# A change to a kernel

A Trainium2 kernel in raw Bass. Each change is traced through the code before it is run; then its result is given, and at the end why.

## The inputs

From the reference program:

~~~python
kernel_name = 'mk_xattn_ffn_d2_seqx_r4_6bf1f6'
~~~

The reference program's inputs, by name, type and shape:

~~~text
x: float32 [16, 128, 512]
ctx_2048: float32 [16, 128, 512]
L0_xattn_Wi: float32 [1536, 16]
L0_xattn_bi: float32 [16]
L0_xattn_Wf: float32 [1536, 16]
L0_xattn_bf: float32 [16]
L0_xattn_ln_scale: float32 [512]
L0_ffn_rms_weight: float32 [512]
L0_ffn_router_w: float32 [512, 8]
L0_ffn_w_gate: float32 [8, 512, 256]
L0_ffn_w_up: float32 [8, 512, 256]
L0_ffn_w_down: float32 [8, 256, 512]
L0_ffn_sw_gate: float32 [512, 256]
L0_ffn_sw_up: float32 [512, 256]
L0_ffn_sw_down: float32 [256, 512]
L1_xattn_q_w: float32 [512, 2048]
L1_xattn_q_b: float32 [2048]
L1_xattn_k_w: float32 [512, 2048]
L1_xattn_k_b: float32 [2048]
L1_xattn_v_w: float32 [512, 2048]
L1_xattn_v_b: float32 [2048]
L1_xattn_ki_w: float32 [512, 2048]
L1_xattn_ki_b: float32 [2048]
L1_xattn_vi_w: float32 [512, 2048]
L1_xattn_vi_b: float32 [2048]
L1_xattn_o_w: float32 [2048, 512]
L1_xattn_o_b: float32 [512]
L1_xattn_nq_s: float32 [2048]
L1_xattn_nkt_s: float32 [2048]
L1_xattn_nki_s: float32 [2048]
L1_ffn_weight: float32 [512, 512]
L1_ffn_bias: float32 [512]
~~~

## The kernel

This version passes the check below. Parts that the changes do not touch are left out, as marked.

~~~python
from contextlib import ExitStack
import numpy as np
import concourse.bass as bass
from concourse import mybir
F32 = mybir.dt.float32
F32R = mybir.dt.float32r
BF16 = mybir.dt.bfloat16
U32 = mybir.dt.uint32
ALU = mybir.AluOpType
ACT = mybir.ActivationFunctionType
AX = mybir.AxisListType.X
P = 128
B, S, D = 16, 128, 512
# ... lines 14 to 16 left out
G = B // GB
# ... lines 18 to 22 left out
H1, DH1 = 16, 128
INNER = H1 * DH1
# ... lines 25 to 38 left out
        self.eng, self.sem, self.base, self.done, self.i, self.per = eng, sem, 0, 0, 0, 0
# ... lines 40 to 48 left out
class Phase:
# ... lines 50 to 66 left out
    def sem(self, name):
        self.sems.append(self.nc.alloc_semaphore(name=f"{self.name}_{name}"))
        return self.sems[-1]
    def hold(self, eng, sem):
        eng.sem_inc(sem, 1)
# ... lines 72 to 79 left out
class RowStats:
# ... lines 81 to 96 left out
    def root(self, act):
        act.wait_ge(self.aggregated, 1)
        self.nc.scalar.activation(self.K.rstd[:], self.K.mv[:, :, 1], ACT.Sqrt, bias=self.K.eps5[:, 0:1]
# ... lines 100 to 118 left out
def values_and_gates(nc, K, M, A, E1, x_split, lead, trail, a, v_dram, tail_dram, split_dram, xn_dram, ct_dram, g_dram):
    with Phase(nc, "values") as ph:
        sb, sem = ph.sb, ph.sem
        QUADS = H1 // 4
        FOURS = [(q, g) for q in range(QUADS) for g in range(G) if (q, g) not in DEFERRED + [TAIL] + LAST_LATE]
        OF = [(q, g * GB + b) for q, g in FOURS for b in range(GB)]
        UNITS = len(OF)
        OPENS = [OF.index((q, 0)) for q in range(QUADS)] + [UNITS]
# ... lines 127 to 129 left out
        GATES = [18 + (UNITS - 13 - 18) // 3 * g for g in range(G)]
        TURN = len(FOURS) % 2
        assert (len(FOURS) - 1 + TURN) % 2
        A.last_four = FOURS[-1]
        stage = [A.kT[:].rearrange("p c n -> p (c n)").rearrange("p (b d) -> p b d", b=GB), A.ctx[:]]
        xn = stage[0]
        raw = A.gmax[:, 2:4, :].rearrange("p k n -> p (k n)").rearrange("p (c n) -> p c n", c=C)
# ... lines 137 to 139 left out
        out = [sb("out", [P, 4, GB, DH1]), A.out]
# ... lines 141 to 145 left out
        bias = sb("bias", [64, 1])
# ... lines 147 to 160 left out
        turned, lead_done, trail_done, plain_done = sem("turned"), sem("lead_done"), sem("trail_done"), sem("plain_done")
        wl_done, wt_done = sem("wl_done"), sem("wt_done")
        product, even_done, odd_done = sem("product"), sem("even_done"), sem("odd_done")
# ... lines 164 to 174 left out
        ps = K.ps
# ... lines 176 to 178 left out
        def _(sp):
# ... lines 180 to 203 left out
            sp.dma_start(bias[0:H0, :], a["L0_xattn_bi"].rearrange("(h a) -> h a", a=1)).then_inc(gates_loaded, 16)
            sp.dma_start(bias[32:32 + H0, :], a["L0_xattn_bf"].rearrange("(h a) -> h a", a=1)).then_inc(gates_loaded, 16)
# ... lines 206 to 214 left out
            for u in range(UNITS):
# ... lines 216 to 222 left out
                if u % 4 == 2 and u >= 6 and u < 6 + 4 * G:
                    g = (u - 6) // 4
                    sp.wait_ge(trail_done, (g + 1) * C)
# ... lines 226 to 268 left out
        def _(pool):
            own = Own(pool, own_pool)
            nc.gpsimd.memset(w_gate[:], 0.0)
            nc.gpsimd.memset(bias[:], 0.0).then_inc(cleared, 1)
# ... lines 273 to 276 left out
            for q in range(1, QUADS):
                pool.wait_ge(raw_loaded, 16 * q)
                if q > 1:
                    pool.wait_ge(product, OPENS[q - 1])
# ... lines 281 to 292 left out
        def _(act):
# ... lines 294 to 297 left out
            def turn_plain(t):
# ... lines 299 to 301 left out
                act.wait_ge(trail_done, t + 1)
# ... lines 303 to 312 left out
            for u in range(UNITS):
                if u + C < G * C:
                    turn_lead(u + C)
                if u % 2 == 0:
                    room(act, u)
                    act.wait_ge(product, u + 1)
# ... lines 319 to 328 left out
                for g in range(G):
# ... lines 330 to 341 left out
                    if at == 5:
# ... lines 343 to 356 left out
                        nc.scalar.activation(fa, fa, ACT.Ln, bias=1.0).then_inc(sp_done, 1)
# ... lines 358 to 368 left out
        def _(dve):
            own = Own(dve, own_dve)
            def turn_trail(t):
                g, c = divmod(t, C)
                dve.wait_ge(lead_done, t + 1)
                nc.vector.tensor_tensor(trail[:, c, g * N:(g + 1) * N], ps[:, bank(t), :],
                                        lead[:, c, g * N:(g + 1) * N].bitcast(F32), ALU.subtract).then_inc(trail_done, 1)
# ... lines 376 to 393 left out
            def open_gates(g):
# ... lines 395 to 397 left out
                nc.vector.scalar_tensor_tensor(irow[:], ps[0:32, 6, :], bias[0:32, :], part[0:32, :], ALU.add, ALU.add)
                nc.vector.scalar_tensor_tensor(part[32:64, :], ps[32:64, 6, :], bias[32:64, :], part[32:64, :], ALU.add,
# ... lines 400 to 421 left out
            for u in range(UNITS):
                if u + C < G * C:
                    turn_trail(u + C)
                if u % 2 == 1:
                    room(dve, u)
                    dve.wait_ge(product, u + 1)
# ... lines 428 to 461 left out
        def _(pe):
            def turn(t):
# ... lines 464 to 466 left out
                if t >= C:
                    last = t - C if t < C + 2 else t - 2
                    pe.wait_ge(trail_done, last + 1)
# ... lines 470 to 474 left out
            def unit(u):
# ... lines 476 to 478 left out
                if q == 0 and b % GB == 0:
                    pe.wait_ge(trail_done, (b // GB + 1) * C)
# ... lines 481 to 486 left out
                ins.then_inc(product, 1)
            def turn_x(g, c):
# ... lines 489 to 494 left out
                else:
                    pe.wait_ge(trail_done, G * C)
# ... lines 497 to 531 left out
            for u in range(UNITS):
# ... lines 533 to 548 left out
        ins = three_passes(nc, ps[:, TAIL_BANKS[b], :], split[:, 1, 0, c, rows], split[:, 1, 1, c, rows], tail_w[:, 0, c],
                           tail_w[:, 1, c], c == 0, c == C - 1)
    return ins
def heads_and_keys(nc, K, M, A, E1, tail_dram, tail_w, tail_v, ctx_dram, ln_scale, xn_dram, ct_dram, g_dram, split_dram, w_dram, b_dram, k_dram, v_dram, rk):
    PER = H0
# ... lines 554 to 559 left out
    UNITS = PER * G
    with Phase(nc, "heads") as ph:
        sb, sem = ph.sb, ph.sem
# ... lines 563 to 572 left out
        raw = sb("raw", [P, 2, C, 2 * P])
# ... lines 574 to 592 left out
        product, key_done, ksq_done, total_blank, total_done = (
            sem("product"), sem("key_done"), sem("ksq_done"), sem("total_blank"), sem("total_done"))
# ... lines 595 to 597 left out
        def after(g, n):
            if n < PER:
                return g, n
            return ((g + 1) % G if isinstance(g, int) else within(nc, (g + 1) & (G - 1), G - 1)), n - PER
        def half(g):
            return g % 2 if isinstance(g, int) else within(nc, g & 1, 1)
        def raw_heads(g):
            return hraw[:, bass.ds(half(g), 1)].rearrange("p a b h e -> p (a b h) e")
        def lagging(g, n, step):
            q, m = divmod(n, PER)
            if not isinstance(g, int) or 0 <= (g + q) * PER + m < UNITS:
# ... lines 609 to 623 left out
        def from_unit(g, m, least):
            return not isinstance(g, int) or unit_number(g, m) >= least
# ... lines 626 to 629 left out
        EARLY = (G - 1) * GB
        block = ph.block()
        ps = K.ps
        @block.sync
        def _(sp):
# ... lines 635 to 666 left out
            def body(g, first, last=False):
                for n in range(PER):
# ... lines 669 to 691 left out
                    if n == LAG:
                        if not first:
                            sp.wait_ge(product, g * PER)
# ... lines 695 to 699 left out
                    if n == LAG and last:
# ... lines 701 to 705 left out
                        sp.dma_start(E1.wcol[:], E1.rms.rearrange("(c p) -> p c", p=P), allow_slow_non_contiguous=True
                                     ).then_inc(E1.small_loaded, 16)
                        sp.dma_start(E1.rw[:], E1.router.rearrange("(c p) e -> p c e", p=P)).then_inc(E1.small_loaded, 16)
# ... lines 709 to 715 left out
            for m in range(PER - LAG + 1, PER):
                if unit_number(G - 1, m) + 3 < UNITS:
# ... lines 718 to 720 left out
            sp.wait_ge(masked, UNITS + AHEAD)
            sp.wait_ge(dec_done, UNITS + 2)
# ... lines 723 to 731 left out
            sp.wait_ge(E1.small_loaded, 32)
            for k in range(2):
                sp.wait_ge(raw_loaded[k], 16 * (UNITS // 4))
# ... lines 735 to 740 left out
        def _(pool):
            pool.sem_inc(norm_done, FIRST)
            pool.sem_inc(res_done, FIRST)
# ... lines 744 to 751 left out
            def value(g, count, b):
                if b == (2 if count == 0 and isinstance(g, int) else 0):
                    pool.wait_ge(loaded_ctx, (count + 1) * GB * 16)
                    if not isinstance(g, int) or g > 1:
# ... lines 756 to 816 left out
            pool.wait_ge(product, (G - 1) * PER)
# ... lines 818 to 831 left out
        def _(act):
            nc.scalar.activation(K.scrap[:], K.ones[:, 0:1], ACT.Exp)
            def exp(g, n, first):
# ... lines 835 to 839 left out
                for b in range(GB):
                    ins = nc.scalar.activation(dec[:, n % 2, b], gmax[:, h // 2 % 4, h % 2 * N + b * S:h % 2 * N + (b + 1) * S],
                                               ACT.Exp, scale=-1.0,
                                               bias=M.nat[:, 0, bass.ds(g1, 1), b, h:h + 1].rearrange("p a h -> p (a h)"))
                ins.then_inc(dec_done, 1)
            def pair(g, k):
                act.wait_ge(pv, g * PER + 2 * k + 2)
                if k == 0 and not (isinstance(g, int) and g == 0):
# ... lines 848 to 863 left out
            def deviation(g):
                act.wait_ge(var_done, g + 1)
                nc.scalar.activation(small[:, 4], small[:, 3], ACT.Sqrt, bias=K.eps6[:, 0:1]).then_inc(std_done, 1)
            def weight_lead(g, m):
                act.wait_ge(raw_loaded[m // 2 % 2], (g * (PER // 4) + m // 4 + 1) * 16)
                if from_unit(g, m, 2):
                    act.wait_ge(product, unit_number(g, m) - 1)
# ... lines 871 to 873 left out
            def keep_key(g, m):
                u = unit_number(g, m)
                if isinstance(g, int) and u == 0:
                    act.wait_ge(kbias_loaded, 16)
                act.wait_ge(product, u + 1)
# ... lines 879 to 881 left out
                nc.scalar.activation(key[:, m % 2, :], ps[:, 6 + m % 2, :], ACT.Identity, bias=kbias[:, m:m + 1]
# ... lines 883 to 886 left out
                nc.scalar.activation(ksq[:, m % 2, :], ps[:, 6 + m % 2, :], ACT.Square, bias=kbias[:, m:m + 1]
# ... lines 888 to 916 left out
            for m in range(PER - LAG, PER + 1):
# ... lines 918 to 923 left out
                if m == PER - LAG + 6:
                    deviation(last)
                    act.wait_ge(early_agg, 1)
                    nc.scalar.activation(K.rstd[:, 0:EARLY], K.mv[:, 0:EARLY, 1], ACT.Sqrt, bias=K.eps5[:, 0:1]
                                         ).then_inc(early_root, 1)
                if m == PER:
                    act.wait_ge(early_ms, 1)
                    nc.scalar.activation(msq[:], msq[:], ACT.Sqrt, bias=K.eps6[:, 0:1]).then_inc(early_rms, 1)
            def keep_tail(b):
                act.wait_ge(tail_product, b + 1)
                if b == 0:
                    act.wait_ge(wt_done, UNITS)
# ... lines 936 to 939 left out
            nc.scalar.activation(rk[:], ps[:, 2, 0:B], ACT.Sqrt, scale=1.0 / INNER, bias=K.eps6[:, 0:1]).then_inc(rk_done, 1)
            keep_tail(1)
            act.wait_ge(late_agg, 1)
            nc.scalar.activation(K.rstd[:, EARLY:], K.mv[:, EARLY:, 1], ACT.Sqrt, bias=K.eps5[:, 0:1]).then_inc(late_root, 1)
# ... lines 944 to 947 left out
            for k in range(2):
                act.wait_ge(key_stored[k], 16 * (UNITS // 2))
# ... lines 950 to 1079 left out
        def _(pe):
# ... lines 1081 to 1106 left out
            def keys(g, m):
                u = unit_number(g, m)
                if m == 0:
                    pe.wait_ge(split_loaded, (g + 1) * 2 * C * 16)
                pe.wait_ge(wt_done, u + 1)
                if from_unit(g, m, 2):
                    pe.wait_ge(ksq_done, u - 1)
                part = lambda k, c: split[:, bass.ds(half(g), 1), k, c, :].rearrange("p a n -> p (a n)")
                for c in range(C):
                    ins = three_passes(nc, ps[:, 6 + m % 2, :], wl[:, m % 2, c, :], wt[:, m % 2, c, :], part(0, c),
                                       part(1, c), c == 0, c == C - 1)
                ins.then_inc(product, 1)
            def body(g, first):
                for n in range(PER):
                    keys_at(g, n, 0, keys, first)
# ... lines 1122 to 1128 left out
            for m in range(PER - LAG, PER):
                keys(G - 1, m)
# ... lines 1131 to 1133 left out
            pe.wait_ge(total_done, UNITS)
# ... lines 1135 to 1140 left out
def mlstm(nc, K, E1, x_split, a, tail_dram, tail_w, tail_v, v_dram, split_dram, ct_dram, k_dram, rk):
    xn_dram = nc.dram_tensor("xn_turned", [C, P, T], F32).ap()
    g_dram = nc.dram_tensor("running_max", [H0 * T], F32).ap()
    with Phase(nc, "mlstm") as ph:
        M, A = Gates(), Ahead()
        M.nat = ph.sb("nat", [P, 2, G, GB, H0])
        A.ctx, A.kT = ph.sb("ctx", [P, GB, D]), ph.sb("kT", [P, C, N])
        A.q, A.gmax = ph.sb("q", [P, 2, N]), ph.sb("gmax", [P, 4, 2 * N])
        A.out = E1.raw[:, 0:4 * GB * DH1].rearrange("p (k b d) -> p k b d", k=4, b=GB)
        A.v_stored = ph.sem("v_stored")
        A.loaded_ctx = ph.sem("loaded_ctx")
        A.g_ring = [ph.sem(f"g_ring{k}") for k in range(4)]
        A.q_ring = [ph.sem(f"q_ring{k}") for k in range(2)]
        A.kT_ring = [ph.sem(f"kT_ring{c}") for c in range(C)]
# ... lines 1155 to 1160 left out
    sb, sem = ph.sb, ph.sem
# ... lines 1162 to 1166 left out
    both = sb("both", [P, B, E])
# ... lines 1168 to 1170 left out
    before = sb("before", [P, P])
# ... lines 1172 to 1205 left out
        own = Own(dve, own_dve)
# ... lines 1207 to 1266 left out
def first_ffn_operands(outer, inner, a):
    E1 = FirstFfn()
    E1.raw, E1.raw_loaded = outer.sb("raw", [P, SHARED]), outer.sem("raw_loaded")
# ... lines 1270 to 1274 left out
    E1.loaded, E1.small_loaded = inner.sem("loaded"), inner.sem("small_loaded")
# ... lines 1276 to 1278 left out
def turned_and_shared(nc, K, R, E1, tail_w, tail_v, v_dram, lead, trail, normal, logits, rows_dram, gate_up_dram, rk, rk_dram):
    UP, DOWN = C * F, 2 * C * F
    GU = C * 2 * F
    EARLY = (G - 1) * GB
    with Phase(nc, "shared") as ph:
        sb, sem = ph.sb, ph.sem
# ... lines 1285 to 1299 left out
        staged, turned, lead_done, trail_done = sem("staged"), sem("turned"), sem("lead_done"), sem("trail_done")
# ... lines 1301 to 1305 left out
        ps = K.ps
# ... lines 1307 to 1340 left out
        def _(act):
            act.wait_ge(ms_done, 1)
            nc.scalar.activation(square[:], square[:], ACT.Sqrt, bias=K.eps6[:, 0:1]).then_inc(rms_done, 1)
            act.wait_ge(E1.small_loaded, 32)
            nc.scalar.activation(rw[:, :, 0, :], E1.rw[:], ACT.Copy).then_inc(rw_lead, 1)
            def turned_rows(g, at):
                for c in chunks(g)[at]:
                    bank = ps[:, 4 * (g % 2) + c, :]
                    act.wait_ge(turned, through(g, c))
                    nc.scalar.activation(lead[:, c, g * N:(g + 1) * N], bank, ACT.Identity, scale=E1.wcol[:, c:c + 1]
# ... lines 1351 to 1354 left out
            def keep_logits(g):
                act.wait_ge(tail_stored, 16)
                act.wait_ge(upright, g + 1)
                nc.scalar.activation(logits[:, g * GB:(g + 1) * GB, :],
                                     logit_bank(g)[:, 0:GB * E].rearrange("p (b e) -> p b e", b=GB),
                                     ACT.Identity).then_inc(logit_done, 1)
# ... lines 1361 to 1377 left out
        def _(dve):
            own = Own(dve, own_late)
            late = slice(EARLY, B)
            own(nc.vector.reciprocal(K.rstd[:, late], K.rstd[:, late]))
            own(nc.vector.tensor_tensor(square[:], K.mv[:, late, 1], K.rstd[:, late], ALU.mult))
            nc.vector.tensor_tensor(square[:], square[:], K.rstd[:, late], ALU.mult).then_inc(ms_done, 1)
# ... lines 1384 to 1393 left out
            own(nc.vector.tensor_tensor(E1.scale[:, late], K.rstd[:, late], square[:], ALU.mult))
            stage_rows(1)
            nc.vector.tensor_tensor(fold[:], K.ident[0:2 * E, 0:E], K.ident[0:2 * E, E:2 * E], ALU.add).then_inc(fold_done, 1)
            dve.wait_ge(E1.small_loaded, 32)
            dve.wait_ge(rw_lead, 1)
            nc.vector.tensor_tensor(rw[:, :, 1, :], E1.rw[:], rw[:, :, 0, :].bitcast(F32), ALU.subtract).then_inc(rw_trail, 1)
            for g in range(G):
                for c in chunks(g):
                    cols = slice(g * N, (g + 1) * N)
                    dve.wait_ge(lead_done, through(g, c))
                    nc.vector.scalar_tensor_tensor(trail[:, c, cols], ps[:, 4 * (g % 2) + c, :], E1.wcol[:, c:c + 1],
                                                   lead[:, c, cols].bitcast(F32), ALU.mult, ALU.subtract
                                                   ).then_inc(trail_done, 1)
# ... lines 1407 to 1428 left out
        def _(act):
            for k in range(2):
                cols = slice(k * D, (k + 1) * D)
                act.wait_ge(trail_done, G * C)
# ... lines 1433 to 1469 left out
        def _(pe):
            def turn_rows(g, at):
                pe.wait_ge(staged, g + 1)
                for c in chunks(g)[at]:
                    if g >= 2:
                        pe.wait_ge(trail_done, through(g - 2, c))
# ... lines 1476 to 1481 left out
            def route(g):
                if g == 0:
                    pe.wait_ge(rw_trail, 1)
                for k, c in enumerate(chunks(g)):
                    cols, w = slice(g * N, (g + 1) * N), rw[:, c].rearrange("p k e -> p (k e)")
                    pe.wait_ge(trail_done, through(g, c))
# ... lines 1488 to 1530 left out
            pe.wait_ge(E1.small_loaded, 32)
# ... lines 1532 to 1543 left out
            pe.wait_ge(trail_done, G * C)
# ... lines 1545 to 1549 left out
def routed_experts(nc, K, R, E1, rows_dram, hid_dram, y_dram, weights, parked, parked_raw, ct_dram, v_w):
# ... lines 1551 to 1556 left out
    with Phase(nc, "routed") as ph:
        sb, sem = ph.sb, ph.sem
# ... lines 1559 to 1564 left out
        raw = [E1.raw[:, 0:GU], sb("raw", [P, GU])[:]]
# ... lines 1566 to 1586 left out
        turned, lead_done, trail_done = sem("turned"), sem("lead_done"), sem("trail_done")
# ... lines 1588 to 1595 left out
        ps = K.ps
# ... lines 1597 to 1603 left out
        def counts(t, least):
            return not isinstance(t[0], int) or number(t) >= least
# ... lines 1606 to 1623 left out
        def from_tile(t, least):
            return not isinstance(t[0], int) or tile_of(t) >= least
# ... lines 1626 to 1716 left out
        def _(act):
# ... lines 1718 to 1793 left out
            def second_slot(t):
# ... lines 1795 to 1797 left out
                if isinstance(t[0], int) and t == (0, 5):
# ... lines 1799 to 1810 left out
        def _(dve):
# ... lines 1812 to 1823 left out
            def trail_of(t):
# ... lines 1825 to 1829 left out
                ins.then_inc(trail_done, 1)
# ... lines 1831 to 1852 left out
            dve.sem_inc(ready, FIRST)
# ... lines 1854 to 1885 left out
        def _(pe):
            def expert_of(t):
                return pe.value_load(R.expert[0:1, bass.ds(number(t), 1)], min_val=0, max_val=E - 1)
            def turn_rows(t):
                n, par = number(t), t[1] % 2
                pe.wait_ge(h_loaded[par], pair(t) * 16 + 16)
                if counts(t, 2):
                    pe.wait_ge(trail_done, n - 1)
# ... lines 1894 to 1896 left out
            def gate_up(t, e):
                n, par = number(t), t[1] % 2
                pe.wait_ge(ready, e + 1)
                pe.wait_ge(trail_done, n + 1)
# ... lines 1901 to 1962 left out
def queries(nc, K, R, A, L, parked, wo, q_ahead, y_dram, w_dram, b_dram, q_dram, v_dram, rstd, tern_w, tern_dram):
    W2 = 2 * P
    FIRST_HEADS = 8
    EARLY = FIRST_HEADS // 2
    HEADS_RING = 3
    RING = 4
    with Phase(nc, "queries") as ph:
        sb, sem = ph.sb, ph.sem
# ... lines 1971 to 1976 left out
        head = sb("head", [P, HEADS_RING, N])
# ... lines 1978 to 1981 left out
        raw = [sb("raw", [P, C, W2])[:], A.rkb[:].rearrange("p k n -> p (k n)").rearrange("p (c n) -> p c n", c=C)]
        wl = sb("wl", [P, EARLY, C, W2], F32R)
        bias = sb("bias", [P, H1])
# ... lines 1985 to 1987 left out
        raw_loaded, bias_loaded = [sem("raw_loaded0"), sem("raw_loaded1")], sem("bias_loaded")
# ... lines 1989 to 1992 left out
        turned, lead_done, trail_done = sem("turned"), sem("lead_done"), sem("trail_done")
        wl_done, wt_done, product, head_done, sq_done, total_done = (
            sem("wl_done"), sem("wt_done"), sem("product"), sem("head_done"), sem("sq_done"), sem("total_done"))
        q_stored = [sem(f"q_stored{k}") for k in range(HEADS_RING)]
        tern_loaded, abs_done, tern_sum, scaled, edged, low_done, tern_done, tern_turned, tern_copied, tern_stored = (
            sem("tern_loaded"), sem("abs_done"), sem("tern_sum"), sem("scaled"), sem("edged"), sem("low_done"),
# ... lines 1999 to 2011 stand in the diff
        def trail(g, c):
            return rows_split[:, g, 1, c, :]
        UNITS = [(h, g) for g in range(G) for h in range(FIRST_HEADS)]
        UNITS += [(h, g) for h in range(FIRST_HEADS, H1 - 4) for g in range(G)]
        UNITS += [(h, g) for g in range(G) for h in range(H1 - 4, H1)]
        SUMMED = {len(UNITS) - 4 * (G - 1 - g) + 2: g for g in range(G - 1)}
        PAIRS = H1 // 2
        CUTS = {}
        for g in range(G - 1):
            through = max(u for u, (h, of) in enumerate(UNITS) if of == g) + 1
            CUTS[through], CUTS[through + 1] = (4 * g, 4 * g + 1), (4 * g + 2, 4 * g + 3)
        LAST = [max(u for u, (h, g) in enumerate(UNITS) if h // 2 == p) for p in range(PAIRS)]
        TURNS = {FIRST_HEADS * g + at: [(g + 1) * C + c for c in cs] for g in range(G - 1) for at, cs in ((5, (0, 1)), (6, (2, 3)))}
# ... lines 2025 to 2027 left out
        def _(sp):
# ... lines 2029 to 2033 left out
            sp.dma_start(bias[:], b_dram.rearrange("(h p) -> p h", p=P), allow_slow_non_contiguous=True).then_inc(bias_loaded, 16)
            def load_ahead(kind):
                for tile, rows_in, by_element, late in A.loads:
                    if late == kind:
                        sp.dma_start(tile, rows_in, allow_slow_non_contiguous=by_element
                                     ).then_inc(ahead_loaded if kind else small_loaded, 16)
# ... lines 2040 to 2050 left out
            for u, (h, g) in enumerate(UNITS):
# ... lines 2052 to 2070 left out
                if u == 54:
                    sp.wait_ge(wt_done, 2 * PAIRS)
                    load_ahead(3)
                    sp.wait_ge(product, LAST[5] + 1)
                    for k in range(HEADS_RING):
                        sp.wait_ge(q_stored[k], 16 * len(range(k, 4, HEADS_RING)))
                    for j in range(4):
                        sp.dma_start(q_ahead[:, j, :], q_dram[j, :, 0:N]).then_inc(q_loaded, 16)
                sp.wait_ge(head_done, u + 1)
                sp.dma_start(q_dram[h, :, g * N:(g + 1) * N], head[:, u % HEADS_RING, :]).then_inc(q_stored[u % HEADS_RING], 16)
            sp.wait_ge(small_loaded, 16 * sum(late == 0 for *_, late in A.loads))
            sp.wait_ge(ahead_loaded, 16 * sum(late > 0 for *_, late in A.loads))
            sp.wait_ge(wo_loaded, 16 * len(A.pieces))
            sp.wait_ge(q_loaded, 16 * 4)
            for k in range(HEADS_RING):
                sp.wait_ge(q_stored[k], 16 * len(range(k, len(UNITS), HEADS_RING)))
        @block.gpsimd
        def _(pool):
            for b in range(B):
                if b >= RING:
                    pool.wait_ge(acc_done, b - RING + 1)
                for j in range(2):
                    nc.gpsimd.indirect_dma_start(
                        out=y[:, b % RING, j, :], out_offset=None, in_=y_dram,
                        in_offset=bass.IndirectOffsetOnAxis(ap=R.slot[:, j, b:b + 1], axis=0)
                    ).then_inc(fetched[b % RING], 16)
            for p in range(EARLY, PAIRS):
                pool.wait_ge(raw_loaded[p % 2], 16 * (p // 2 + 1))
                pool.wait_ge(product, LAST[p - EARLY] + 1)
# ... lines 2100 to 2103 left out
            pool.wait_ge(small_loaded, 16 * sum(late == 0 for *_, late in A.loads))
            for b in range(B):
                pool.wait_ge(product, BIASED + b)
# ... lines 2107 to 2110 left out
        def _(act):
# ... lines 2112 to 2117 left out
            def root(g):
                act.wait_ge(aggregated, g + 1)
                nc.scalar.activation(K.rstd[:, g * GB:(g + 1) * GB], K.mv[:, g * GB:(g + 1) * GB, 1], ACT.Sqrt,
                                     bias=K.eps5[:, 0:1]).then_inc(rooted, 1)
            def turn_lead(t):
                g, c = divmod(t, C)
                act.wait_ge(turned, t + 1)
                nc.scalar.activation(lead(g, c), ps[:, bank(t), :], ACT.Copy).then_inc(lead_done, 1)
            def keep_late(n):
                i, b = LATE[n]
                if n:
                    act.wait_ge(late_product, n)
                nc.scalar.activation(values[i][:, :, b, :], ps[:, LATE_BANKS[n % 4], :].rearrange("p (h e) -> p h e", h=4), ACT.Copy
                                     ).then_inc(late_kept, 1)
            keep_late(0)
            weight_lead(0)
            weight_lead(1)
            for n in range(1, 5):
                keep_late(n)
            root(0)
            for n in range(5, BEFORE_TURN):
                keep_late(n)
            for t in range(C):
                turn_lead(t)
            weight_lead(2)
            for n in range(BEFORE_TURN, len(LATE)):
                keep_late(n)
            weight_lead(3)
# ... lines 2146 to 2155 stand in the diff
                                     ).then_inc(sq_done, 1)
                if u % FIRST_HEADS == 3 and u // FIRST_HEADS + 1 < G:
                    root(u // FIRST_HEADS + 1)
                for t in TURNS.get(u, ()):
                    turn_lead(t)
                for i in CUTS.get(u, ()):
                    act.wait_ge(wo_loaded, 16 * len(A.pieces))
                    nc.scalar.activation(wo[:, i, 0], A.raw[:, i], ACT.Copy).then_inc(wo_lead, 1)
                if u == 33:
# ... lines 2165 to 2171 left out
            nc.scalar.activation(rstd[:], ps[:, 6, 0:B], ACT.Sqrt, scale=1.0 / INNER, bias=K.eps6[:, 0:1]
                                 ).then_inc(std_done, 1)
        @block.vector
        def _(dve):
# ... lines 2176 to 2210 left out
            def turn_trail(t):
                g, c = divmod(t, C)
                dve.wait_ge(lead_done, t + 1)
                nc.vector.tensor_tensor(trail(g, c), ps[:, bank(t), :], lead(g, c).bitcast(F32), ALU.subtract
                                        ).then_inc(trail_done, 1)
            def add_square(u):
                h, g = UNITS[u]
# ... lines 2218 to 2221 left out
                else:
                    dve.wait_ge(total_done, max(v for v in range(u) if UNITS[v][1] == g) + 1)
                    nc.vector.tensor_tensor(t, t, sq[:, u % 2, :], ALU.add).then_inc(total_done, 1)
            weight_trail(0)
            weight_trail(1)
            for b in range(GB):
                add_expert_rows(b)
            normalise(0)
            for t in range(C):
# ... lines 2231 to 2241 stand in the diff
                for t in TURNS.get(u, ()):
                    turn_trail(t)
                for i in CUTS.get(u, ()):
                    dve.wait_ge(wo_lead, i + 1)
                    nc.vector.tensor_tensor(wo[:, i, 1], A.raw[:, i], wo[:, i, 0].bitcast(F32), ALU.subtract
                                            ).then_inc(wo_trail, 1)
# ... lines 2248 to 2256 left out
                    nc.vector.tensor_scalar(low, tern, edge[:, 1:2], None, ALU.is_lt).then_inc(low_done, 1)
                if u == 37:
                    dve.wait_ge(low_done, 1)
                    nc.vector.scalar_tensor_tensor(tern, tern, edge[:, 0:1], low, ALU.is_gt, ALU.subtract
                                                   ).then_inc(tern_done, 1)
# ... lines 2262 to 2267 stand in the diff
            def turn(t):
                g, c = divmod(t, C)
                pe.wait_ge(staged, g + 1)
                if t >= C:
                    pe.wait_ge(trail_done, t - C + 1 if t < C + 2 else t - 1)
# ... lines 2273 to 2285 left out
            for n in range(1, BEFORE_TURN):
# ... lines 2287 to 2289 left out
            for n in range(BEFORE_TURN, len(LATE)):
                late_unit(n)
            def group_sums(g):
                pe.wait_ge(total_done, max(v for v, unit in enumerate(UNITS) if unit[1] == g) + 1)
                for b in range(g * GB, (g + 1) * GB):
                    ins = nc.tensor.matmul(ps[:, 6, b:b + 1], total[:, b * S:(b + 1) * S], K.ones[:, 0:1],
                                           start=True, stop=True)
                return ins
# ... lines 2298 to 2304 stand in the diff
                else:
# ... lines 2306 to 2311 stand in the diff
                for t in TURNS.get(u, ()):
                    turn(t)
                if u == 34:
                    pe.wait_ge(abs_done, 1)
                    nc.tensor.matmul(ps[:, 6, 0:1], K.ones[:], rows[:], start=True, stop=True).then_inc(tern_sum, 1)
                if u in (39, 41):
# ... lines 2318 to 2330 left out
def attend_weights(ph, o_w, o_b, v_b, nq, nk, k_dram, v_dram, rk_dram):
    A = Weights()
    A.raw = ph.sb("raw", [P, H1, D])
    A.kcol, A.qcol, A.vbias = (ph.sb(n, [P, H1]) for n in ("kcol", "qcol", "vbias"))
    A.obias = ph.sb("obias", [P, D])
    A.rkb = ph.sb("rkb", [P, 2, N])
    A.k, A.v = ph.sb("k", [P, 4, N]), ph.sb("v", [P, 4, GB, DH1])
    A.pieces = [(A.raw[:, 2 * k:2 * k + 2], o_w[2 * k * P:2 * (k + 1) * P, :].rearrange("(h p) d -> p h d", p=P))
                for k in range(H1 // 2)]
    A.loads = [(A.obias[:], o_b.partition_broadcast(P), False, 0),
               (A.rkb[:, 0, :], rk_dram[0:N].partition_broadcast(P), False, 3),
               (A.k[:], k_dram[0:4, :, 0:N].rearrange("h p t -> p h t"), False, 2),
               (A.v[:].rearrange("p h b e -> p h (b e)"), v_dram[0:4, :, 0:GB, :].rearrange("h l b e -> l h (b e)"), False, 2)]
    A.loads += [(t[:], d.rearrange("(h p) -> p h", p=P), True, 0) for t, d in ((A.kcol, nk), (A.qcol, nq), (A.vbias, v_b))]
    return A
def attend_and_last(nc, K, A, L, wo, q_ahead, q_dram, k_dram, v_dram, rq, rk_dram, tern_dram, out):
    QUADS = H1 // 4
    IT = G * QUADS
    EARLY = (G - 1) * GB
    with Phase(nc, "attend") as ph:
        sb, sem = ph.sb, ph.sem
        raw = A.raw
        ol, kn, tern_bias = sb("ol", [P, 2, 4, N], F32R), sb("kn", [P, 2, N]), sb("tern_bias", [P, D])
# ... lines 2354 to 2360 left out
        kcol, qcol, vbias, obias = A.kcol, A.qcol, A.vbias, A.obias
        rkb = A.rkb
# ... lines 2363 to 2371 left out
        col_done = sem("col_done")
        CUT = H1 - 4
        kn_done, scores, max_done, exp_done, sum_done, prob_done = (
            sem("kn_done"), sem("scores"), sem("max_done"), sem("exp_done"), sem("sum_done"), sem("prob_done"))
# ... lines 2376 to 2378 left out
        def group(it):
            return it >> 2 if isinstance(it, int) else within(nc, it >> 2, G - 1)
        def quad_of(it):
            return it & 3 if isinstance(it, int) else within(nc, it & 3, QUADS - 1)
        def half(g):
            return g % 2 if isinstance(g, int) else within(nc, g & 1, 1)
# ... lines 2385 to 2392 left out
        def ahead(it, par, j, d, step):
            q, k = divmod(j + d, 4)
            if not isinstance(it, int) or 0 <= it + q < IT:
# ... lines 2396 to 2400 left out
        tern_loaded, staged, rows_turned, lead_done, trail_done, product, y_done, stored = (
            sem("tern_loaded"), sem("staged"), sem("rows_turned"), sem("lead_done"), sem("trail_done"),
            sem("product"), sem("y_done"), sem("stored"))
        early, late = slice(0, EARLY), slice(EARLY, B)
        block = ph.block()
        ps = K.ps
        @block.sync
        def _(sp):
# ... lines 2409 to 2421 left out
            def load_rkb(g):
                sp.dma_start(rkb[:, bass.ds(half(g), 1), :].rearrange("p a n -> p (a n)"),
                             rk_dram[bass.ds(g * N, N)].partition_broadcast(P)).then_inc(rkb_loaded, 16)
            def loads(it):
                for j in range(4):
                    sp.wait_ge(kn_done, (it - 1) * 4 + j + 1)
# ... lines 2428 to 2430 left out
                    if not (isinstance(i, int) and i == 0):
# ... lines 2432 to 2435 left out
                    if not (isinstance(i, int) and i == 0):
# ... lines 2437 to 2440 left out
            for it in range(1, QUADS):
                loads(it)
            with sp.Fori(1, G) as g:
                loads(g * QUADS)
                load_rkb(within(nc, (g + 1) & (G - 1), G - 1))
                for it in range(1, QUADS):
                    loads(g * QUADS + it)
            sp.wait_ge(scores, (IT - 2) * 4 + 4)
            load_q(IT - 1, 3)
            for j in range(1, 4):
                sp.wait_ge(mixed, (IT - 2) * 4 + j + 1)
                load_v(IT - 1, j)
            sp.wait_ge(rkb_loaded, 16 * G)
            sp.dma_start(tern_bias[:], L.bias_dram.partition_broadcast(P)).then_inc(tern_bias_loaded, 16)
            sp.wait_ge(scores, IT * 4)
            sp.dma_start(ternT.rearrange("p c d -> p (c d)").bitcast(F32), tern_dram).then_inc(tern_loaded, 16)
# ... lines 2457 to 2461 left out
        def _(pool):
            pool.sem_inc(wo_ready, QUADS - 1)
# ... lines 2464 to 2469 left out
            pool.sem_inc(wo_ready, 1 + IT - QUADS)
# ... lines 2471 to 2482 left out
        def _(act):
            for first in (exp_done, probT_done,):
                act.sem_inc(first, FIRST)
            nc.scalar.activation(K.scrap[:], K.ones[:, 0:1], ACT.Exp)
            def softmax(it, j):
# ... lines 2488 to 2490 left out
                for b in range(GB):
                    ins = nc.scalar.activation(prob[:, j % 2, b, :], ps[:, j % 2, b * S:(b + 1) * S], ACT.Exp,
                                               bias=row[:, j % 2, 1, b:b + 1], scale=rq[:, bass.ds(g * GB + b, 1)],
# ... lines 2494 to 2498 left out
            def head(it, par, j):
                act.wait_ge(mixed, it * 4 + j + 1)
                ph.hold(act, held_act)
                nc.scalar.activation(ol[:, par, j, :], ps[:, 4 + j % 2, :], ACT.Identity,
                                     bias=vbias[:, bass.ds(quad_of(it) * 4 + j, 1)]).then_inc(ol_done, 1)
            def weight_lead(i):
                nc.scalar.activation(wol[:, i], raw[:, i], ACT.Copy).then_inc(wol_done, 1)
            def body(it, par):
                for j in range(4):
                    ahead(it, par, j, 1, lambda i, p, k: softmax(i, k))
                    ahead(it, par, j, -1, head)
                    turned(it, j)
                    if isinstance(it, int) and it == 1:
# ... lines 2512 to 2515 left out
            nc.scalar.activation(K.rstd[:, early], K.mv[:, early, 1], ACT.Sqrt, bias=K.eps5[:, 0:1]).then_inc(early_root, 1)
            head(IT - 1, 1, 3)
            act.wait_ge(shifted, 1)
            act.wait_ge(wo_ready, QUADS)
            for b in range(EARLY):
                nc.scalar.activation(L.normal[:, b, :], K.x[:, b, :], ACT.Identity, scale=K.rstd[:, b:b + 1],
                                     bias=L.shift[:, b:b + 1]).then_inc(normal_done, 1)
# ... lines 2523 to 2527 left out
            act.wait_ge(late_agg, 1)
            nc.scalar.activation(K.rstd[:, late], K.mv[:, late, 1], ACT.Sqrt, bias=K.eps5[:, 0:1]).then_inc(late_root, 1)
            for g in range(1, G):
                leads(g)
        @block.vector
# ... lines 2533 to 2540 stand in the diff
                if j == 0 and not (isinstance(it, int) and it < QUADS):
                    dve.wait_ge(rkb_loaded, group(it) * 16)
                nc.vector.scalar_tensor_tensor(kn[:, j % 2, :], k[:, j, :], kcol[:, bass.ds(quad_of(it) * 4 + j, 1)],
                                               rkb[:, bass.ds(half(group(it)), 1), :].rearrange("p a n -> p (a n)"), ALU.mult, ALU.mult).then_inc(kn_done, 1)
            def peak(it, j):
# ... lines 2546 to 2570 left out
            def body(it, par):
                for j in range(4):
                    ahead(it, par, j, -6, lambda i, p, k: add(i, k))
                    ahead(it, par, j, 3, lambda i, p, k: keys(i, k))
# ... lines 2575 to 2577 left out
                    if isinstance(it, int) and it >= IT - 2:
                        slot = (it - IT + 2) * 4 + j
                        if slot < 6:
                            for b in (2 * slot, 2 * slot + 1):
                                row_stats.batch(b)
                        if slot == 6:
                            dve.wait_ge(row_stats.summed, EARLY)
# ... lines 2585 to 2592 stand in the diff
            peak(0, 1)
            blocks(dve, body)
            rest(IT - 1, 1, 3)
            dve.wait_ge(early_root, 1)
            own(nc.vector.reciprocal(K.rstd[:, early], K.rstd[:, early]))
            nc.vector.scalar_tensor_tensor(L.shift[:], K.mv[:, early, 0], -1.0, K.rstd[:, early], ALU.mult, ALU.mult
# ... lines 2599 to 2601 left out
            def trails(g):
                for c in range(C):
                    dve.wait_ge(lead_done, g * C + c + 1)
                    nc.vector.tensor_tensor(trail[:, g, c, :], ps[:, c, :], lead[:, g, c, :].bitcast(F32), ALU.subtract
                                            ).then_inc(trail_done, 1)
            def finish(g):
                for b in range(g * GB, (g + 1) * GB):
                    dve.wait_ge(product, b + 1)
# ... lines 2610 to 2623 left out
            nc.vector.reciprocal(K.rstd[:, late], K.rstd[:, late]).then_inc(late_inverted, 1)
# ... lines 2625 to 2635 left out
        def _(pe):
            for first in (final,):
                pe.sem_inc(first, FIRST)
            def n_before(it, j):
                return not isinstance(it, int) or it * 4 + j >= 2
            def score(it, j):
                if not (isinstance(it, int) and it == 0):
                    pe.wait_ge(q_ring[j], it * 16)
# ... lines 2644 to 2652 stand in the diff
                if n_before(it, j):
                    pe.wait_ge(probT_done, FIRST + it * 4 + j - 1)
                for b in range(GB):
                    ins = nc.tensor.transpose(ps[:, 2 + j % 2, b * S:(b + 1) * S], prob[:, j % 2, b, :], K.ident[:])
                ins.then_inc(prob_T, 1)
            def mix(it, j):
                pe.wait_ge(probT_done, FIRST + it * 4 + j + 1)
                if not (isinstance(it, int) and it == 0):
# ... lines 2661 to 2667 left out
            def output(it, par, b):
# ... lines 2669 to 2671 left out
                if not isinstance(it, int) or it * GB + b >= 2:
# ... lines 2673 to 2691 left out
            def turn_rows(g):
# ... lines 2693 to 2696 left out
                for c in range(C):
                    if g:
                        pe.wait_ge(trail_done, (g - 1) * C + c + 1)
# ... lines 2700 to 2703 left out
            def products(g):
                pe.wait_ge(trail_done, (g + 1) * C)
                for b in range(g * GB, (g + 1) * GB):
# ... lines 2707 to 2715 left out
                    ins.then_inc(product, 1)
# ... lines 2717 to 2734 left out
def two_layers(nc, a, out):
# ... lines 2736 to 2738 left out
    v_dram = nc.dram_tensor("v_heads", [H1, S, B, DH1], F32).ap()
# ... lines 2740 to 2749 left out
    tail_v = nc.alloc_sbuf_tensor_at("tail_v", [P, 4, GB, DH1], F32, offset=TAIL_V)
# ... lines 2751 to 2754 left out
    with ExitStack() as stack:
# ... lines 2756 to 2762 left out
        K.ps = stack.enter_context(nc.psum_tensor("banks", [P, 8, 512], F32))
# ... lines 2764 to 2780 left out
        L = LastWeights()
# ... lines 2782 to 2809 left out
~~~

## The check

Each version is built for the chip and then run in the instruction-level simulator with its race detector on. The run must end, and the outputs must be finite and agree with the reference within bounds. A version can fail by a data race, a semaphore race, a deadlock, NaN or inf, wrong values, a read of memory that it has not written, or a refusal by the build. The simulator fills memory that was never written with NaN and refuses most reads of bytes that still belong to an earlier tile.

## Change 1, to the kernel above

~~~diff
--- before.py
+++ after.py
@@ -1999,13 +1999,13 @@
             sem("tern_done"), sem("tern_turned"), sem("tern_copied"), sem("tern_stored"))
         small_loaded, wo_loaded, wo_lead, wo_trail, bias_done = (
             sem("small_loaded"), sem("wo_loaded"), sem("wo_lead"), sem("wo_trail"), sem("bias_done"))
-        q_loaded = sem("q_loaded")
+        q_loaded, col_done, kn_begun = sem("q_loaded"), sem("col_done"), sem("kn_begun")
         sums, std_done, rq_done, ahead_loaded = sem("sums"), sem("std_done"), sem("rq_done"), sem("ahead_loaded")
         late_product, late_kept, late_stored = sem("late_product"), sem("late_kept"), sem("late_stored")
         block = ph.block()
         ps = K.ps
         LATE = [(i, b) for i in range(len(DEFERRED)) for b in range(GB)]
-        BEFORE_TURN = 7
+        BEFORE_TURN = 8
         BIASED = 36
         def lead(g, c):
             return rows_split[:, g, 0, c, :]
@@ -2146,10 +2146,11 @@
             act.wait_ge(bias_loaded, 16)
             for u, (h, g) in enumerate(UNITS):
                 act.wait_ge(product, u + 1)
-                if u >= HEADS_RING:
-                    act.wait_ge(q_stored[u % HEADS_RING], 16 * (u // HEADS_RING))
-                nc.scalar.activation(head[:, u % HEADS_RING, :], ps[:, u % 4, :], ACT.Identity, bias=bias[:, h:h + 1]
-                                     ).then_inc(head_done, 1)
+                if u < len(UNITS) - 1:
+                    if u >= HEADS_RING:
+                        act.wait_ge(q_stored[u % HEADS_RING], 16 * (u // HEADS_RING))
+                    nc.scalar.activation(head[:, u % HEADS_RING, :], ps[:, u % 4, :], ACT.Identity, bias=bias[:, h:h + 1]
+                                         ).then_inc(head_done, 1)
                 if u >= 2:
                     act.wait_ge(total_done, u - 1)
                 nc.scalar.activation(sq[:, u % 2, :], ps[:, u % 4, :], ACT.Square, bias=bias[:, h:h + 1]
@@ -2231,11 +2232,32 @@
                 turn_trail(t)
             for p in range(2, EARLY):
                 weight_trail(p)
+            def keep_last(u):
+                h, _ = UNITS[u]
+                dve.wait_ge(product, u + 1)
+                dve.wait_ge(bias_loaded, 16)
+                dve.wait_ge(q_stored[u % HEADS_RING], 16 * (u // HEADS_RING))
+                nc.vector.tensor_scalar(head[:, u % HEADS_RING, :], ps[:, u % 4, :], bias[:, h:h + 1], None, ALU.add
+                                        ).then_inc(head_done, 1)
+            def first_keys():
+                dve.wait_ge(small_loaded, 16 * sum(late == 0 for *_, late in A.loads))
+                nc.vector.scalar_tensor_tensor(A.kcol[:], A.kcol[:], DH1 ** -0.5, A.qcol[:], ALU.mult, ALU.mult
+                                               ).then_inc(col_done, 1)
+                dve.wait_ge(col_done, 1)
+                dve.wait_ge(ahead_loaded, 16 * sum(late > 0 for *_, late in A.loads))
+                dve.wait_ge(wo_trail, 2)
+                for j in range(2):
+                    ins = nc.vector.scalar_tensor_tensor(A.raw[:, j, :], A.k[:, j, :], A.kcol[:, j:j + 1], A.rkb[:, 0, :],
+                                                         ALU.mult, ALU.mult)
+                ins.then_inc(kn_begun, 1)
             for u in range(len(UNITS)):
                 g, k = divmod(u, FIRST_HEADS)
                 ahead = g + 1 < G
                 if ahead and k < GB:
                     add_expert_rows((g + 1) * GB + k)
+                if u == len(UNITS) - 1:
+                    first_keys()
+                    keep_last(u)
                 add_square(u)
                 if ahead and k == GB - 1:
                     normalise(g + 1)
@@ -2262,6 +2284,7 @@
             dve.wait_ge(std_done, 1)
             nc.vector.reciprocal(rstd[:], rstd[:]).then_inc(rq_done, 1)
             dve.wait_ge(rq_done, 1)
+            dve.wait_ge(kn_begun, 1)
             dve.wait_ge(wo_trail, 4 * (G - 1))
         @block.tensor
         def _(pe):
@@ -2298,7 +2321,7 @@
             for u, (h, g) in enumerate(UNITS):
                 p = h // 2
                 pe.wait_ge(wt_done, 2 * p + 2)
-                if u < FIRST_HEADS * G and h == 0:
+                if u < FIRST_HEADS * G and h == 0 and g:
                     pe.wait_ge(trail_done, (g + 1) * C)
                 if u >= 4:
                     pe.wait_ge(sq_done, u - 3)
@@ -2306,6 +2329,8 @@
                     pe.wait_ge(late_kept, len(LATE) - 3 + LATE_BANKS.index(u))
                 w = slice(h % 2 * P, (h % 2 + 1) * P)
                 for c in range(C):
+                    if u == 0:
+                        pe.wait_ge(trail_done, c + 1)
                     ins = three_passes(nc, ps[:, u % 4, :], wl[:, p % EARLY, c, w], wt[:, p % EARLY, c, w], lead(g, c),
                                        trail(g, c), c == 0, c == C - 1)
                 ins.then_inc(product, 1)
@@ -2533,8 +2558,8 @@
         def _(dve):
             for first in (acc_done, ot_done,):
                 dve.sem_inc(first, FIRST)
+            dve.sem_inc(kn_done, 2)
             own = Own(dve, own_dve)
-            own(nc.vector.scalar_tensor_tensor(kcol[:], kcol[:], DH1 ** -0.5, qcol[:], ALU.mult, ALU.mult))
             def keys(it, j):
                 if not (isinstance(it, int) and it == 0):
                     dve.wait_ge(k_ring[j], it * 16)
@@ -2585,8 +2610,6 @@
                             for b in range(EARLY):
                                 ins = nc.vector.bn_aggr(K.mv[:, b, :], K.stats[:, b, :])
                             ins.then_inc(early_agg, 1)
-            keys(0, 0)
-            keys(0, 1)
             peak(0, 0)
             keys(0, 2)
             divide(0, 0)
@@ -2644,9 +2667,11 @@
                 pe.wait_ge(kn_done, it * 4 + j + 1)
                 if n_before(it, j):
                     pe.wait_ge(exp_done, FIRST + it * 4 + j - 1)
+                first_two = isinstance(it, int) and it == 0 and j < 2
+                keys = raw[:, j] if first_two else kn[:, j % 2]
                 for b in range(GB):
                     s = slice(b * S, (b + 1) * S)
-                    ins = nc.tensor.matmul(ps[:, j % 2, s], q[:, j, s], kn[:, j % 2, s], start=True, stop=True)
+                    ins = nc.tensor.matmul(ps[:, j % 2, s], q[:, j, s], keys[:, s], start=True, stop=True)
                 ins.then_inc(scores, 1)
             def turn_prob(it, j):
                 pe.wait_ge(prob_done, it * 4 + j + 1)
~~~

### Trace

1. Hunks in order.
 - New `queries` semaphores `col_done` and `kn_begun`; `BEFORE_TURN` goes from 7 to 8.
 - ACT skips the `head` copy for the last unit but keeps its Square.
 - DVE gains `keep_last` (PSUM bank `u % 4`, `head`, `head_done`) and `first_keys` (`A.kcol`, `A.raw[:, 0:2]`).
 - DVE waits for `kn_begun` at its end.
 - PE unit 0 waits for `trail_done` per chunk.
 - In `attend`, `kn_done` starts at 2, and the scaling of `kcol`, `keys(0, 0)` and `keys(0, 1)` are gone.
 - `score` reads `raw[:, j]` for the first two heads.

2. Unit numbering. G = 4, GB = 4, C = 4 and N = 512. Units 0..31 are four groups of eight heads. Units 32..47 are heads 8..11, head by head. Units 48..63 are heads 12..15, group by group. The last unit is u = 63, head 15, group 3. It uses PSUM bank 3 and ring slot 0.

3. `BEFORE_TURN = 8`. PE issues late units 1..7 and then the turns. ACT performs `keep_late` 0..7 and then `turn_lead` 0..3. Both sides use the same constant, so their orders match. `root(0)` still comes after `keep_late(4)`, so `staged` does not depend on the moved copy. The old bound already called `keep_late(6)`, and LATE grows in fours, so index 7 exists. The body of `late_unit` is left out.

4. Is the early start of unit 0 safe? It writes bank 0 after `trail_done >= 1`, and chunk c reads `lead(0, c)` and `trail(0, c)` after `trail_done >= c + 1`. `turn_trail(t)` itself waits for `lead_done >= t + 1`, so both halves are ready. By chunk 3 all four are waited for, which covers units 1..7. Groups 1..3 keep `(g + 1) * C` at h = 0. Bank 0 would matter only if turns 1..3 used it. `bank` and `LATE_BANKS` are left out, so that point cannot be settled from print. The accumulation group stays whole, since a wait issues no matmul.

5. Can `head_done` be met by the wrong increment? ACT gives increments 1..63 and DVE gives the 64th. SP waits for 63 before storing unit 62. If DVE could increment before ACT finished unit 62, that wait could be met early. DVE reaches `keep_last(63)` after `add_square(62)`, which must consume `sq[:, 0, :]`. Its wait is in the omitted lines. ACT writes head 62 before Square 62, and ScalarE is a strict FIFO. With the expected wait for the 63rd square, the 64th increment follows the 63rd.

6. Ring slot for unit 63. Slot 0 earlier held units 0, 3, ..., 60, which is 21 stores. `dve.wait_ge(q_stored[u % HEADS_RING], 16 * (u // HEADS_RING))` waits for 336 = 16 * 21. SP issues store 60 after `head_done >= 61`, which ACT supplies. The final SP wait expects 22 stores in slot 0, and unit 63 makes the 22nd. No cycle forms.

7. Can `first_keys` block SP, which then waits for `head_done >= 64`? It needs `small_loaded` and `ahead_loaded` in full. The rkb load is issued at u = 54 after `wt_done >= 2 * PAIRS`, before SP reaches 63. The kind 2 loads are issued in omitted lines. At u = 54, `product >= LAST[5] + 1` is 48, which is long past. The printed waits do not cycle.

8. Are the bytes of `A.raw[:, 0:2]` free? CUTS begin at u = 52 with pieces 0 and 1. ACT reads `A.raw[:, i]` into `wo[:, i, 0]`. DVE waits for `wo_lead >= i + 1`, reads it and increments `wo_trail`. The wait `wo_trail >= 2` makes both reads complete. ACT waited for `wo_loaded` on every piece, so no DMA write remains. The total by u = 61 is 12, matching `4 * (G - 1)`.

9. Operands of the early keys. `A.k[:, j, :]` holds head j of group 0. `A.rkb[:, 0, :]` is group 0, loaded after its use as weight staging. `A.kcol[:, j:j + 1]` is scaled once and `col_done` orders its reread on DVE. The later kcol reads in `attend` see the same scaled value, because the old scaling is removed. Each output is [128, 512] fp32, the shape and dtype of `kn[:, j % 2]`, and is legal on VectorE.

10. `attend` counts. `kn_done` is 2 before any keys, so `score(0, 0)` needs 1 and `score(0, 1)` needs 2. `keys(0, 2)` makes 3. SP's loads for it = 1 may replace `A.k[:, 0]` once `kn_done >= 1`. Its old value was read before `kn_begun`, which DVE waits for at the end of `queries`. `raw[:, 0]` and `raw[:, 1]` are read at it = 0 only. Aliases of `raw` are in omitted lines. Dropping the first `own` call removes its own count and wait together.

11. Bank 3 at u = 63. ACT waits for `product >= 64` and `total_done >= 62`, then reads `ps[:, 3, :]` for Square. DVE waits for `product >= 64` and reads the same bank in `keep_last`. No printed semaphore orders these reads. The Trainium skill's PSUM page says that reads by ScalarE and VectorE in one bank and quadrant can collide too. Both are reads, so no value depends on their order; only a time overlap could matter.

12. How near is that overlap? Square 63 can start as soon as product 64 lands, since `total_done >= 62` is earlier. DVE must first finish `add_square(62)`, then the small scaling, then two 512-wide fp32 operations of roughly 0.7 us each. From product 63, ACT needs two activations (about 1.3 us), DVE one add, and then first_keys, reaching roughly 4 us. Unit 64's twelve matmuls take about 2.6 us, and Square ends near 3.3 us. The reads likely miss each other, though the margin comes from durations and not from a wait.

13. Weighing. Counts, operands and buffer lifetimes hold in the printed lines. The riskiest new access is the unordered double read of bank 3, which no line closes; it is a possible bank conflict rather than a certain one. The riskiest new write, into `A.raw[:, 0:2]`, is closed by `dve.wait_ge(wo_trail, 2)`. The forecast is a pass, with a bank conflict reported for bank 3 as the main alternative.

Verdict before the run: it passes the check (chance of passing: 60 in 100).

### Result

The version failed with a data race.

~~~text
PsumBankConflict: PSUM bank conflict (core 0): DVE READ(banks) and the earlier Activation READ(banks) both use PSUM bank 3, partitions 0-31, and nothing orders them: the earlier instruction is Activation instruction #1308 and engine DVE is only synchronized with Activation instructions through #1307.
Prior Instruction I-12271 : ACT Activation wait:S[queries_total_done]>=62 out=[dt.float32@queries_sq_set+512:[[1024, 128], [1, 512]]] in=[dt.float32@banks_set+1536:[[4096, 128], [1, 512]], dt.float32@queries_bias_set+15:[[16, 128], [1, 1]], 1, 0] func=ActivationFunctionType.Square  update:S[queries_sq_done]++1
Current Instruction I-12714 : DVE TensorScalarPtr wait:S[queries_q_stored0]>=336 out=[dt.float32@queries_head_set:[[1536, 128], [1, 512]]] in=[dt.float32@banks_set+1536:[[4096, 128], [1, 512]], dt.float32@queries_bias_set+15:[[16, 128], [1, 1]]] op0=AluOpType.add reverse0=False op1=AluOpType.bypass reverse1=False apply_transpose=False is_tensor_scalar_addr=False is_scalar_tensor_tensor=False is_tensor_tensor_scan=False negate_second_output=False  update:S[queries_head_done]++1
~~~

## Trying a fix

Step 11 found it: Activation #1308, Square 63, and the DVE add in `keep_last` read bank 3. `product` >= 64 releases both, and DVE knows Activation only through #1307. `keep_last` must wait for `sq_done` 64; durations cannot replace that.

~~~diff
--- before.py
+++ after.py
@@ -2236,4 +2236,5 @@
                 h, _ = UNITS[u]
                 dve.wait_ge(product, u + 1)
+                dve.wait_ge(sq_done, u + 1)
                 dve.wait_ge(bias_loaded, 16)
                 dve.wait_ge(q_stored[u % HEADS_RING], 16 * (u // HEADS_RING))
~~~

Square 63 itself increments `sq_done` to 64, so DVE's bank 3 read follows it. Square 63 needs `product` 64 and `total_done` 62, both supplied before `keep_last`, so no cycle forms. The 64th `head_done` also follows ACT's 63rd. No count or space changes. The remaining risk is a later fault in `attend`, such as a left-out writer of `raw` or `kcol`, which the first stop may have hidden; a pass is likelier. Chance of passing: 85 in 100.

The patched version passed the check.

The run confirms the cause, and `dve.wait_ge(sq_done, u + 1)` in `keep_last` cures it; the patched version was not run on a chip. The `product` wait above it is now implied, since Square 63 itself waited for that count. `product` 64 need not have arrived before `keep_last` begins, as the try put it; no cycle forms because none of the printed waits before unit 63's matmuls needs anything from `keep_last`. The patch gives up only the overlap of the two bank 3 reads, which the hardware forbids anyway. Running the copy on ACT after Square 63 would also order them, but would take it off DVE.

## Why change 1 failed

Two different engines on one PSUM bank and quadrant need an order between them, reads against reads included. The rule comes from the message and from the Trainium skill's PSUM page.

In the kernel before the change, ACT made both reads of the bank in its own queue, which is strict FIFO.

On a chip, an overlap in time raises `PSUM_COLLISION` and colliding readers mostly get wrong data, so the results on a chip can be wrong whenever the reads meet. Whether they would meet was not run.

The trace in hindsight. Step 11 found the exact pair: "No printed semaphore orders these reads." Step 12 then dismissed it: "The reads likely miss each other, though the margin comes from durations and not from a wait." Step 13 went on to forecast a pass while admitting that "no line closes" it. The assumption was that estimated durations could satisfy a race check, which asks for an order.

Step 12 names "Unit 64", but the units end at 63; product 64 belongs to unit 63. Its "roughly 4 us" for DVE is also generous. From product 63, two activations (1.3), one add (0.7), a small operation (0.2) and two keys (1.4) give about 3.6 us, against Square's end near 3.3. By these estimates the margin is only a few tenths of a microsecond.

To carry over. When a change moves one of two accesses to the same bank and quadrant of PSUM to another engine, look for a wait, direct or through other engines, that orders it against the access left behind. An estimate of durations does not close that pair, even when both accesses are reads.
